# Graph attention layer with edge softmax, scatter aggregation and feed-forward network

A Trainium2 kernel in raw Bass, and a series of changes to it. Each change is traced through the code, then its result is given.

Four stages run in turn: edge scores in `score_stage`, a softmax over edges in `softmax_stage`, weighted messages scattered into `agg_dram` in `message_stage`, and normalisation with a feed-forward network in `node_stage`. Each stage gives each engine it uses its own instruction stream, and the streams are ordered by semaphores; in the steps over groups the counts come from `times` and `use`. `node_stage` works through 98 groups of 512 rows. Rings of 8 `xt`, 4 `z`, 2 `zn` and 2 `o` buffers let the sync, Pool, scalar, tensor and vector engines work on different groups in one step. In PSUM, `FF` takes four banks, `T` is the first two of them, and the two `Y` tensors take the other four.

## The inputs

The reference program's inputs, by name, type and shape:

~~~text
x: float32 [50000, 256]
src: int32 [12500]
dst: int32 [12500]
L0_gnn_Wq: float32 [256, 256]
L0_gnn_Wk: float32 [256, 256]
L0_gnn_Wv: float32 [256, 256]
L0_gnn_Wo_w: float32 [256, 256]
L0_gnn_Wo_b: float32 [256]
L0_gnn_ln1_g: float32 [256]
L0_gnn_ln1_b: float32 [256]
L0_gnn_ln2_g: float32 [256]
L0_gnn_ln2_b: float32 [256]
L0_gnn_ffn_w1: float32 [256, 512]
L0_gnn_ffn_b1: float32 [512]
L0_gnn_ffn_w2: float32 [512, 256]
L0_gnn_ffn_b2: float32 [256]
~~~

## The kernel

This version passes the check below. Parts that the changes do not touch are left out, as marked.

~~~python
import numpy as np
import concourse.bass as bass
from concourse import mybir
from contextlib import ExitStack
N, E, D, H, F = 50000, 12500, 256, 8, 512
P = 128
KD = D // P
KF = F // P
HD = D // H
SCALE = HD ** -0.5
LN_EPS = 1e-5
SUM_EPS = 1e-8
GT = 4
GR = GT * P
EG = -(-E // GR)
EP = EG * GR
SC = P // H
SE = EP // SC
NG = -(-N // GR)
NFILL = 2 * EG
FR = -(-N // (P * NFILL))
NP = P * NFILL * FR
SKIP = 1 << 17
# ... lines 24 to 26 left out
ACT = mybir.ActivationFunctionType
ALU = mybir.AluOpType
AX = mybir.AxisListType
# ... lines 30 to 34 left out
    def exists(self, n):
        return self.i is not None or 0 <= self.c < n
    def times(self, k, extra=0):
        return k * self.c + extra if self.i is None else self.i * (k * self.unroll) + (k * self.c + extra)
    def after(self, k):
        assert self.i is None or self.c >= k
        return self.c >= k
    def use(self, ring, k=1, extra=0):
        c = self.c // ring + 1
        return k * c + extra if self.i is None else self.i * (k * (self.unroll // ring)) + (k * c + extra)
def pipeline(engine, first, last, lo, hi, unroll, body):
    for c in range(first, lo):
        body(Step(c))
    with engine.Fori(0, (hi - lo) // unroll) as i:
        for k in range(unroll):
            body(Step(lo + k, i, unroll))
    for c in range(hi, last):
        body(Step(c))
# ... lines 53 to 55 left out
def score_stage(nc, x, ends_cols, wq, wk, wv, wo_b, vt, score_dram, agg_dram):
    with ExitStack() as ctx:
        def sb(name, shape, dt=f32):
            return ctx.enter_context(nc.sbuf_tensor(name, shape, dt))
        def sem(name):
            return ctx.enter_context(nc.semaphore(name))
# ... lines 62 to 83 left out
        T = ctx.enter_context(nc.psum_tensor("a_T", [P, KD, GR], f32))
        Q = ctx.enter_context(nc.psum_tensor("a_Q", [P, KD, GR], f32))
        K = ctx.enter_context(nc.psum_tensor("a_K", [P, KD, GR], f32))
        V0 = ctx.enter_context(nc.psum_tensor("a_V0", [P, GR], f32))
        S = ctx.enter_context(nc.psum_tensor("a_S", [P, GR], f32))
        V = [V0[:, :], K[:, 0, :]]
# ... lines 90 to 103 left out
        FIRST, LO, HI = -4, 2, 2 + (EG - 6) // 4 * 4
        with nc.Block() as block:
            @block.sync
            def _(sp):
                sp.dma_start(idx[:], ends_cols).then_inc(idx_in, 16)
                for raw, w in zip(w_raw, (wq, wk, wv)):
                    sp.dma_start(raw, w.rearrange("(k p) n -> p k n", p=P)).then_inc(w_in, 16)
                def step(s):
                    if s.exists(EG):
                        sp.wait_ge(s_out, s.times(1, 1))
                        sp.dma_start(score_dram[:, bass.ds(s.times(GR), GR)], score[s.c % 2][:])\
                          .then_inc(stored[s.c % 2], 16)
                pipeline(sp, 0, EG, LO, HI, 4, step)
                for r in range(2):
                    sp.wait_ge(stored[r], 16 * ((EG + 1 - r) // 2))
                sp.wait_ge(filled, 16 * NFILL)
            @block.gpsimd
            def _(pool):
# ... lines 122 to 133 left out
                def step(s):
                    g = s + 4
                    if g.exists(EG):
                        r = g.c % 4
                        for side in range(2):
                            if g.after(4):
                                pool.wait_ge(h_done[side], g.times(1, -3))
                        nc.gpsimd.tensor_copy(idx_now[g.c % 4][:], idx[:, bass.ds(g.times(2 * GT), 2 * GT)]).then_inc(idx_set, 1)
                        hold(pool, idx_set, g.times(1, 1), pool_passed)
                        for side in range(2):
                            for j in range(GT):
                                nc.gpsimd.indirect_dma_start(
                                    xg[side][r][:, j, :], None, x,
                                    bass.IndirectOffsetOnAxis(idx_now[g.c % 4][:, side * GT + j:side * GT + j + 1], 0),
                                ).then_inc(gathered[side][r], 16)
                    g = s + 2
                    if g.exists(EG):
                        r = g.c % 2
                        hold(pool, mv_done, g.times(1, 1), pool_passed)
                        nc.gpsimd.tensor_scalar(nmean[:, r], mv[:, r, :, :, 0], -1.0, 0.0, ALU.mult, ALU.add)
                        nc.gpsimd.tensor_scalar(veps[:, r], mv[:, r, :, :, 1], 1.0, LN_EPS, ALU.mult, ALU.add)\
                            .then_inc(veps_done, 1)
                        pool.wait_ge(veps_done, g.times(1, 1))
                        nc.gpsimd.tensor_tensor(rstd[:, r], veps[:, r], mhalf[:], ALU.pow).then_inc(rstd_done, 1)
                        pool.wait_ge(rstd_done, g.times(1, 1))
                        nc.gpsimd.tensor_tensor(nmr[:, r], nmean[:, r], rstd[:, r], ALU.mult)\
                            .then_inc(nmr_done, 1)
                pipeline(pool, FIRST, EG, LO, HI, 4, step)
            @block.vector
            def _(dve):
# ... lines 164 to 166 left out
                for n in range(3):
                    dve.wait_ge(w_hi_done, n + 1)
                    nc.vector.tensor_tensor(w_lo[n][:], w_raw[n], w_hi[n][:].bitcast(f32), ALU.subtract)\
                        .then_inc(w_split, 1)
                def step(s):
                    g = s + 2
                    if g.exists(EG):
# ... lines 174 to 194 left out
                    if g.exists(EG):
                        for side in range(2):
                            for c in range(KD):
                                dve.wait_ge(hi_done[side], g.times(KD, c + 1))
                                nc.vector.tensor_tensor(ht_lo[side][:, c, :], T[:, c, :],
                                                        ht_hi[side][:, c, :].bitcast(f32), ALU.subtract)\
                                    .then_inc(lo_done[side], 1)
                pipeline(dve, FIRST, EG, LO, HI, 4, step)
            @block.scalar
            def _(act):
                act.dma_start(bias_row[:], wo_b.broadcast_to([P, D])).then_inc(bias_in, 16)
                act.wait_ge(bias_in, 16)
                act.wait_ge(w_split, 3)
                table = agg_dram.rearrange("(n p r) d -> n p r d", n=NFILL, p=P)
                def step(s):
                    if s.exists(EG):
                        for n in range(NFILL // EG):
# ... lines 212 to 214 left out
                        for c in range(KD):
                            act.wait_ge(k_done, s.times(KD, c + 1))
                            if s.after(1):
                                act.wait_ge(prod_done, s.times(KD, c - 1))
                            nc.scalar.copy(ksb[:, c, :], K[:, c, :]).then_inc(k_out, 1)
                    g = s + 1
                    def high_part(side):
                        for c in range(KD):
                            act.wait_ge(t_done[side], g.times(1, 1))
                            nc.scalar.copy(ht_hi[side][:, c, :], T[:, c, :]).then_inc(hi_done[side], 1)
                    if g.exists(EG):
                        high_part(0)
                    if s.exists(EG):
                        for c in range(KD):
                            act.wait_ge(v_done, s.times(KD, c + 1))
                            nc.scalar.copy(vt[:, c, bass.ds(s.times(GR), GR)], V[c]).then_inc(v_out, 1)
                    if g.exists(EG):
                        high_part(1)
                    if s.exists(EG):
                        act.wait_ge(s_done, s.times(1, 1))
                        if s.after(2):
                            act.wait_ge(stored[s.c % 2], (s + -2).use(2, 16))
                        nc.scalar.mul(score[s.c % 2][:], S[0:H, :], SCALE).then_inc(s_out, 1)
                    g = s + 2
                    if g.exists(EG):
                        r = g.c % 2
                        act.wait_ge(nmr_done, g.times(1, 1))
                        act.wait_ge(rstd_done, g.times(1, 1))
                        for side in range(2):
                            if g.after(1):
                                act.wait_ge(t_done[side], g.times(1))
                            act.wait_ge(gathered[side][g.c % 4], g.use(4, 16 * GT))
                            for j in range(GT):
                                ins = nc.scalar.activation(h[side][:, j, :], xg[side][g.c % 4][:, j, :], ACT.Relu,
# ... lines 249 to 252 left out
            def _(pe):
# ... lines 254 to 261 left out
                def transpose(g, side):
                    pe.wait_ge(h_done[side], g.times(1, 1))
                    if side == 1:
                        pe.wait_ge(lo_done[0], g.times(KD, KD))
                    elif g.after(1):
                        pe.wait_ge(lo_done[1], g.times(KD))
                    for j in range(GT):
                        for k in range(KD):
                            ins = nc.tensor.transpose(T[:, k, j * P:(j + 1) * P],
                                                      h[side][:, j, k * P:(k + 1) * P], ident[:])
                    ins.then_inc(t_done[side], 1)
                def step(s):
                    g = s + 1
                    if s.exists(EG):
                        pe.wait_ge(lo_done[0], s.times(KD, KD))
                        if s.after(1):
                            pe.wait_ge(prod_done, s.times(KD))
                        for c in range(KD):
                            project(Q[:, c, :], 0, 0, c).then_inc(q_done, 1)
                        pe.wait_ge(lo_done[1], s.times(KD, KD))
                        if s.after(1):
                            pe.wait_ge(v_out, s.times(KD))
# ... lines 284 to 302 left out
def softmax_stage(nc, dst_windows, score_dram, alpha_dram, cont_dram):
    with ExitStack() as ctx:
        def sb(name, shape, dt=f32):
            return ctx.enter_context(nc.sbuf_tensor(name, shape, dt))
        def sem(name):
            return ctx.enter_context(nc.semaphore(name))
# ... lines 309 to 318 left out
        row_ps = ctx.enter_context(nc.psum_tensor("b_row_ps", [P, 2, P], f32))
        col_ps = ctx.enter_context(nc.psum_tensor("b_col_ps", [P, 512], f32))
# ... lines 321 to 324 left out
        with nc.Block() as block:
            @block.gpsimd
            def _(pool):
                nc.gpsimd.memset(ident[:], 0.0).then_inc(consts, 1)
                nc.gpsimd.memset(one[:], 1.0).then_inc(consts, 1)
                pool.wait_ge(consts, 2)
                nc.gpsimd.affine_select(out=ident[:], in_=ident[:], compare_op=ALU.not_equal, fill=1.0, base=0,
                                        pattern=[[-1, P]], channel_multiplier=1).then_inc(consts, 1)
# ... lines 333 to 370 left out
            @block.scalar
            def _(act):
                act.wait_ge(dve_done, marks["shifted"])
                nc.scalar.activation(weight[:], score[:], ACT.Exp).then_inc(exp_done, 1)
            @block.tensor
            def _(pe):
                pe.wait_ge(consts, 3)
                for number, (out, back) in enumerate(((fwd, 0), (run, 1), (fwd, 0), (run, 1))):
                    last = out[:, 0:1] if back else out[:, SE - 1:SE]
                    pe.wait_ge(dve_done, marks["scan", number])
                    nc.tensor.matmul(row_ps[0:1, 0, :], last, ident[:], start=True, stop=True)
                    nc.tensor.matmul(row_ps[0:1, 1, :], ends[:, back:back + 1], ident[:], start=True, stop=True)\
                        .then_inc(rows_done, 1)
                    pe.wait_ge(dve_done, marks["carry", number])
                    nc.tensor.matmul(col_ps[:, 0:1], carry[0:1, back:back + P], one[:], start=True, stop=True)\
                        .then_inc(col_done, 1)
            @block.sync
            def _(sp):
                sp.dma_start(score[:], score_dram.rearrange("h (c e) -> (h c) e", c=SC)).then_inc(loaded, 16)
                sp.dma_start(dst[:], dst_windows).then_inc(loaded, 16)
                sp.wait_ge(dve_done, marks["cont"])
                sp.dma_start(cont_dram.rearrange("o (c e) -> (o c) e", c=SC), cont[0:SC, 0:SE]).then_inc(stored, 16)
                sp.wait_ge(dve_done, marks["alpha"])
                sp.dma_start(alpha_dram.rearrange("h (c e) -> (h c) e", c=SC), weight[:]).then_inc(stored, 16)
                sp.wait_ge(stored, 32)
def message_stage(nc, dst_cols, next_cols, wo, wo_b, vt, alpha_dram, cont_dram, agg_dram):
    with ExitStack() as ctx:
        def sb(name, shape, dt=f32):
            return ctx.enter_context(nc.sbuf_tensor(name, shape, dt))
        def sem(name):
            return ctx.enter_context(nc.semaphore(name))
# ... lines 402 to 412 left out
        A = [ctx.enter_context(nc.psum_tensor(f"c_A{r}", [P, KD, GR], f32)) for r in range(2)]
        Y = [ctx.enter_context(nc.psum_tensor(f"c_Y{r}", [P, GT, D], f32)) for r in range(2)]
# ... lines 415 to 420 left out
        FIRST, LO, HI = -1, 3, EG - 2
        with nc.Block() as block:
            @block.sync
            def _(sp):
                sp.dma_start(dst[:], dst_cols).then_inc(loaded, 16)
                sp.dma_start(nxt[:], next_cols).then_inc(loaded, 16)
                sp.dma_start(w[:], wo.rearrange("(k p) n -> p k n", p=P)).then_inc(loaded, 16)
                sp.dma_start(bias_row[:], wo_b.broadcast_to([P, D])).then_inc(loaded, 16)
                def step(s):
                    g = s + 1
                    if g.exists(EG):
                        r = g.c % 2
                        if g.after(2):
                            sp.wait_ge(total_done, g.times(KD, -KD))
                        sp.dma_start(alpha[r][:], alpha_dram[:, bass.ds(g.times(GR), GR)]).then_inc(group_in[r], 16)
                        sp.dma_start(cont[r][:], cont_dram[:, bass.ds(g.times(GR), GR)].broadcast_to([P, GR]))\
                          .then_inc(group_in[r], 16)
                pipeline(sp, FIRST, EG, LO, HI, 2, step)
            @block.tensor
            def _(pe):
                pe.wait_ge(consts, 3)
                pe.wait_ge(loaded, 64)
                def step(s):
                    g = s + 1
                    if g.exists(EG):
                        r = g.c % 2
                        pe.wait_ge(group_in[r], g.use(2, 32))
                        if g.after(2):
                            pe.wait_ge(msg_done, g.times(KD, -KD))
                        for c in range(KD):
                            nc.tensor.matmul(A[r][:, c, :], spread[:, c, :], alpha[r][:], start=True, stop=True)\
                                .then_inc(a_done, 1)
                    if s.exists(EG):
                        r = s.c % 2
                        pe.wait_ge(total_done, s.times(KD, KD))
                        if s.after(2):
                            pe.wait_ge(rows_done, s.times(1, -1))
                        for j in range(GT):
                            for k in range(KD):
                                ins = nc.tensor.matmul(Y[r][:, j, :], total[r][:, k, j * P:(j + 1) * P], w[:, k, :],
                                                       start=(k == 0), stop=(k == KD - 1))
                        ins.then_inc(y_done, 1)
                pipeline(pe, FIRST, EG, LO, HI, 2, step)
            @block.vector
            def _(dve):
                dve.wait_ge(loaded, 64)
                nc.vector.tensor_tensor(same[:], dst[:], nxt[:], ALU.is_equal).then_inc(same_done, 1)
                dve.wait_ge(same_done, 1)
                nc.vector.scalar_tensor_tensor(row_of[:], same[:], float(SKIP), dst[:], ALU.mult, ALU.add)\
                    .then_inc(index_done, 1)
                def step(s):
                    if s.exists(EG):
                        r = s.c % 2
                        dve.wait_ge(group_in[r], s.use(2, 32))
                        if s.after(2):
                            dve.wait_ge(y_done, s.times(1, -1))
                        for c in range(KD):
                            dve.wait_ge(a_done, s.times(KD, c + 1))
                            nc.vector.tensor_tensor(msg[r][:, c, :], A[r][:, c, :],
                                                    vt[:, c, bass.ds(s.times(GR), GR)], ALU.mult).then_inc(msg_done, 1)
                        for c in range(KD):
                            dve.wait_ge(msg_done, s.times(KD, c + 1))
                            if s.after(1):
                                dve.wait_ge(total_done, s.times(KD, c - 1))
                            before = total[1 - r][:, c, GR - 1:GR] if s.after(1) else 0.0
                            nc.vector.tensor_tensor_scan(total[r][:, c, :], cont[r][:], msg[r][:, c, :], before,
                                                         ALU.mult, ALU.add).then_inc(total_done, 1)
                    g = s + -1
                    if g.exists(EG):
                        r = g.c % 2
                        dve.wait_ge(y_done, g.times(1, 1))
                        if g.after(2):
                            dve.wait_ge(scattered[r], (g + -2).use(2, 16 * GT))
                        nc.vector.tensor_tensor(rows[r][:], Y[r][:], bias_row[:].rearrange("p (j d) -> p j d", j=1)
                                                .broadcast_to([P, GT, D]), ALU.add).then_inc(rows_done, 1)
                pipeline(dve, 0, EG + 1, LO, HI, 2, step)
            @block.gpsimd
            def _(pool):
                nc.gpsimd.memset(spread[:], 1.0).then_inc(consts, 1)
                pool.wait_ge(consts, 1)
                nc.gpsimd.affine_select(out=spread[:], in_=spread[:], compare_op=ALU.is_ge, fill=0.0, base=0,
                                        pattern=[[P, KD], [1, P]], channel_multiplier=-HD).then_inc(consts, 1)
                pool.wait_ge(consts, 2)
                nc.gpsimd.affine_select(out=spread[:], in_=spread[:], compare_op=ALU.is_ge, fill=0.0, base=HD - 1,
                                        pattern=[[-P, KD], [-1, P]], channel_multiplier=HD).then_inc(consts, 1)
                pool.wait_ge(index_done, 1)
                def step(s):
                    if s.exists(EG):
                        r = s.c % 2
                        pool.wait_ge(rows_done, s.times(1, 1))
                        nc.gpsimd.tensor_copy(row_now[r][:], row_of[:, bass.ds(s.times(GT), GT)]).then_inc(row_set, 1)
                        hold(pool, row_set, s.times(1, 1), passed)
                        for j in range(GT):
                            nc.gpsimd.indirect_dma_start(
                                agg_dram, bass.IndirectOffsetOnAxis(row_now[r][:, j:j + 1], 0),
                                rows[r][:, j, :], None, bounds_check=N - 1, oob_is_err=False,
                            ).then_inc(scattered[r], 16)
                pipeline(pool, 0, EG, LO, HI, 2, step)
                for r in range(2):
                    pool.wait_ge(scattered[r], 16 * GT * ((EG + 1 - r) // 2))
def node_stage(nc, x, given, w1, w2, out, agg_dram):
    with ExitStack() as ctx:
        def sb(name, shape, dt=f32):
            return ctx.enter_context(nc.sbuf_tensor(name, shape, dt))
        def sem(name):
            return ctx.enter_context(nc.semaphore(name))
        def psum(name, shape):
            return ctx.enter_context(nc.psum_tensor(name, shape, f32))
        XR, ZR, NR = 8, 4, 4
# ... lines 530 to 532 left out
        g1_col, b1_col, fb1_col = sb("d_g1_col", [P, KD]), sb("d_b1_col", [P, KD]), sb("d_fb1_col", [P, KF])
        g2_row, b2_wide = sb("d_g2_row", [P, D]), sb("d_b2_wide", [P, GT, D])
        res_col = sb("d_res_col", [P, KD])
        ident = sb("d_ident", [P, P])
        mhalf = sb("d_mhalf", [P, GT])
        xt = [sb(f"d_x{r}", [P, GT, D]) for r in range(XR)]
        z = [sb(f"d_z{r}", [P, GT, D]) for r in range(ZR)]
        zn = [sb(f"d_zn{r}", [P, GT, D]) for r in range(2)]
        zt_hi, zt_lo = sb("d_zt_hi", [P, KD, GR], f32r), sb("d_zt_lo", [P, KD, GR], f32r)
        act_hi, act_lo = sb("d_act_hi", [P, KF, GR], f32r), sb("d_act_lo", [P, KF, GR], f32r)
        ut = sb("d_ut", [P, KD, GR])
        o = [sb(f"d_o{r}", [P, GT, D]) for r in range(2)]
        norm = {n: dict(stats=sb(f"d_stats_{n}", [P, NR, GT, 6]), mv=sb(f"d_mv_{n}", [P, NR, GT, 2]),
                        veps=sb(f"d_veps_{n}", [P, NR, GT]), rstd=sb(f"d_rstd_{n}", [P, NR, GT]),
                        nmean=sb(f"d_nmean_{n}", [P, NR, GT]), nmr=sb(f"d_nmr_{n}", [P, NR, GT]), stats_done=sem(f"d_stats_done_{n}"),
                        mv_done=sem(f"d_mv_done_{n}"), veps_done=sem(f"d_veps_done_{n}"),
                        rstd_done=sem(f"d_rstd_done_{n}"), nmr_done=sem(f"d_nmr_done_{n}")) for n in "xzy"}
        FF = psum("d_F", [P, KF, GR])
        T = FF[:, 0:KD, :]
        Y = [psum(f"d_Y{r}", [P, GT, D]) for r in range(2)]
        w_in, consts, prep, bias_ps = sem("d_w_in"), sem("d_consts"), sem("d_prep"), sem("d_bias_ps")
        x_in = [sem(f"d_x_in{r}") for r in range(XR)]
        b2_in = [sem(f"d_b2_in{r}") for r in range(XR)]
        agg_in = [sem(f"d_agg_in{r}") for r in range(ZR)]
        stored = [sem(f"d_stored{r}") for r in range(2)]
        h_done, zn_done = sem("d_h_done"), sem("d_zn_done")
        t_done, hi_done, lo_done = sem("d_t_done"), sem("d_hi_done"), sem("d_lo_done")
        f_done, gelu_done, ghi_done, glo_done = sem("d_f_done"), sem("d_gelu_done"), sem("d_ghi_done"), sem("d_glo_done")
        ut_done = sem("d_ut_done")
        ffn_done, centred, o_done = sem("d_ffn_done"), sem("d_centred"), sem("d_o_done")
        passed, pool_passed = sem("d_passed"), sem("d_pool_passed")
        v = given
        vectors = ((g1_col, v["g1_col"]), (b1_col, v["b1_col"]), (fb1_col, v["fb1_col"]),
                   (g2_row, v["g2"].broadcast_to([P, D])),
                   (b2_wide, v["b2"].rearrange("o (j d) -> o j d", j=1).broadcast_to([P, GT, D])),
                   (res_col, v["fb2_col"]))
        N_IN = 16 * (2 + len(vectors))
        FIRST, LAST = -6, NG + 1
        PREP = 8
        def rows_of(table, g):
            at = g.times(GR) if g.i is not None or g.c < NG - 1 else N - GR
            return table[bass.ds(at, GR), :].rearrange("(p j) d -> p j d", j=GT)
        with nc.Block() as block:
            @block.sync
            def _(sp):
                sp.dma_start(w1_raw[:], w1.rearrange("(k p) n -> p k n", p=P)).then_inc(w_in, 16)
                sp.dma_start(w2_raw[:], w2.rearrange("(k p) n -> p k n", p=P)).then_inc(w_in, 16)
                for to, of in vectors:
                    sp.dma_start(to[:], of).then_inc(w_in, 16)
                def step(s):
                    g = s + 6
                    if g.exists(NG):
                        if g.after(XR):
                            sp.wait_ge(o_done, g.times(1, 1 - XR))
                        sp.dma_start(xt[g.c % XR][:], rows_of(x, g)).then_inc(x_in[g.c % XR], 16)
                    g = s + -1
                    if g.exists(NG):
                        sp.wait_ge(o_done, g.times(1, 1))
                        if g.i is None and g.c == NG - 1:
                            sp.wait_ge(stored[(g.c - 1) % 2], (g + -1).use(2, 16))
                        sp.dma_start(rows_of(out, g), o[g.c % 2][:]).then_inc(stored[g.c % 2], 16)
                for s in range(FIRST, LAST):
                    step(Step(s))
                for r in range(2):
                    sp.wait_ge(stored[r], 16 * ((NG + 1 - r) // 2))
            @block.gpsimd
            def _(pool):
                nc.gpsimd.memset(ident[:], 0.0).then_inc(consts, 1)
                nc.gpsimd.memset(mhalf[:], -0.5).then_inc(consts, 1)
                pool.wait_ge(consts, 2)
                nc.gpsimd.affine_select(out=ident[:], in_=ident[:], compare_op=ALU.not_equal, fill=1.0, base=0,
                                        pattern=[[-1, P]], channel_multiplier=1).then_inc(consts, 1)
                pool.wait_ge(w_in, N_IN)
                def scales(n, g):
                    q, r = norm[n], g.c % NR
                    hold(pool, q["mv_done"], g.times(1, 1), pool_passed)
                    if n != "y":
                        nc.gpsimd.tensor_scalar(q["nmean"][:, r], q["mv"][:, r, :, 0], -1.0, 0.0, ALU.mult, ALU.add)
                    nc.gpsimd.tensor_scalar(q["veps"][:, r], q["mv"][:, r, :, 1], 1.0, LN_EPS, ALU.mult, ALU.add)\
                        .then_inc(q["veps_done"], 1)
                    pool.wait_ge(q["veps_done"], g.times(1, 1))
                    nc.gpsimd.tensor_tensor(q["rstd"][:, r], q["veps"][:, r], mhalf[:], ALU.pow)\
                        .then_inc(q["rstd_done"], 1)
                    if n != "y":
                        pool.wait_ge(q["rstd_done"], g.times(1, 1))
                        nc.gpsimd.tensor_tensor(q["nmr"][:, r], q["nmean"][:, r], q["rstd"][:, r], ALU.mult)\
                            .then_inc(q["nmr_done"], 1)
                def step(s):
                    g = s + 3
                    if g.exists(NG):
                        pool.wait_ge(h_done, g.times(1, 1))
                        pool.dma_start(z[g.c % ZR][:], rows_of(agg_dram, g), accum_op=ALU.add)\
                            .then_inc(agg_in[g.c % ZR], 16)
                        pool.dma_start(xt[g.c % XR][:], b2_wide[:], accum_op=ALU.add).then_inc(b2_in[g.c % XR], 16)
                    g = s + 4
                    if g.exists(NG):
                        scales("x", g)
                    g = s + -1
                    if g.exists(NG):
                        scales("y", g)
                    g = s + 2
                    if g.exists(NG):
                        scales("z", g)
                for s in range(FIRST, LAST):
                    step(Step(s))
            @block.vector
            def _(dve):
                n = [0]
                def done(ins):
                    n[0] += 1
                    ins.then_inc(prep, 1)
                    dve.wait_ge(prep, n[0])
                dve.wait_ge(w_in, N_IN)
                dve.wait_ge(bias_ps, 1)
                done(nc.vector.tensor_tensor(fb1_col[:], fb1_col[:], FF[:, 0, 0:KF], ALU.add))
                for k in range(KD):
                    done(nc.vector.tensor_scalar(w1_raw[:, k, :], w1_raw[:, k, :], g1_col[:, k:k + 1], None, ALU.mult))
                done(nc.vector.tensor_copy(w1_hi[:], w1_raw[:]))
                done(nc.vector.tensor_tensor(w1_lo[:], w1_raw[:], w1_hi[:].bitcast(f32), ALU.subtract))
                done(nc.vector.tensor_copy(w2_hi[:], w2_raw[:]))
                done(nc.vector.tensor_tensor(w2_lo[:], w2_raw[:], w2_hi[:].bitcast(f32), ALU.subtract))
                done(nc.vector.tensor_tensor(res_col[:], res_col[:], b1_col[:], ALU.add))
                def statistics(name, g, t):
                    q, r = norm[name], g.c % NR
                    for j in range(GT):
                        nc.vector.bn_stats(q["stats"][:, r, j, :], t[:, j, :]).then_inc(q["stats_done"], 1)
                    hold(dve, q["stats_done"], g.times(GT, GT), passed)
                    for j in range(GT):
                        ins = nc.vector.bn_aggr(q["mv"][:, r, j, :], q["stats"][:, r, j, :])
                    ins.then_inc(q["mv_done"], 1)
                def low_part(s, c):
                    dve.wait_ge(ghi_done, s.times(KF, c + 1))
                    nc.vector.tensor_tensor(act_lo[:, c, :], FF[:, c, :], act_hi[:, c, :].bitcast(f32),
                                            ALU.subtract).then_inc(glo_done, 1)
                def step(s):
                    y = s + -1
                    q, yr, yn = norm["y"], y.c % 2, y.c % NR
                    if y.exists(NG):
                        dve.wait_ge(ffn_done, y.times(1, 1))
                        statistics("y", y, Y[yr])
                        dve.wait_ge(q["mv_done"], y.times(1, 1))
                        for j in range(GT):
                            nc.vector.scalar_tensor_tensor(Y[yr][:, j, :], Y[yr][:, j, :], q["mv"][:, yn, j, 0:1],
                                                           g2_row[:], ALU.subtract, ALU.mult).then_inc(centred, 1)
                    if s.exists(NG):
                        low_part(s, 0)
                    g = s + 2
                    if g.exists(NG):
                        dve.wait_ge(agg_in[g.c % ZR], g.use(ZR, 16))
                        statistics("z", g, z[g.c % ZR])
                    if s.exists(NG):
                        low_part(s, 1)
                        low_part(s, 2)
                    if y.exists(NG):
                        dve.wait_ge(q["rstd_done"], y.times(1, 1))
                        dve.wait_ge(b2_in[y.c % XR], y.use(XR, 16))
                        dve.wait_ge(centred, y.times(GT, GT))
                        if y.after(2):
                            dve.wait_ge(stored[yr], (y + -2).use(2, 16))
                        for j in range(GT):
                            ins = nc.vector.scalar_tensor_tensor(o[yr][:, j, :], Y[yr][:, j, :], q["rstd"][:, yn, j:j + 1],
                                                                 xt[y.c % XR][:, j, :], ALU.mult, ALU.add)
                        ins.then_inc(o_done, 1)
                    if s.exists(NG):
                        low_part(s, 3)
                    g = s + 1
                    if g.exists(NG):
                        dve.wait_ge(hi_done, g.times(1, 1))
                        nc.vector.tensor_tensor(zt_lo[:], T, zt_hi[:].bitcast(f32), ALU.subtract).then_inc(lo_done, 1)
                    g = s + 5
                    if g.exists(NG):
                        dve.wait_ge(x_in[g.c % XR], g.use(XR, 16))
                        statistics("x", g, xt[g.c % XR])
                for s in range(FIRST, LAST):
                    step(Step(s))
            @block.scalar
            def _(act):
                act.wait_ge(prep, PREP)
                def normalize(name, g, to, of, j, func=ACT.Identity):
                    q, r = norm[name], g.c % NR
                    return nc.scalar.activation(to[:, j, :], of[:, j, :], func, bias=q["nmr"][:, r, j:j + 1],
                                                scale=q["rstd"][:, r, j:j + 1])
                def step(s):
                    def norm_z(tiles):
                        g = s + 1
                        if g.exists(NG):
                            if 0 in tiles:
                                act.wait_ge(norm["z"]["nmr_done"], g.times(1, 1))
                                if g.after(2):
                                    act.wait_ge(t_done, g.times(1, -1))
                            for j in tiles:
                                ins = normalize("z", g, zn[g.c % 2], z[g.c % ZR], j)
                            if GT - 1 in tiles:
                                ins.then_inc(zn_done, 1)
                    def norm_x(tiles):
                        g = s + 4
                        if g.exists(NG):
                            if 0 in tiles:
                                act.wait_ge(norm["x"]["nmr_done"], g.times(1, 1))
                            for j in tiles:
                                ins = normalize("x", g, z[g.c % ZR], xt[g.c % XR], j, ACT.Relu)
                            if GT - 1 in tiles:
                                ins.then_inc(h_done, 1)
                    def gelu(c):
                        if s.exists(NG):
                            act.wait_ge(f_done, s.times(KF, c + 1))
                            nc.scalar.activation(FF[:, c, :], FF[:, c, :], ACT.Gelu, bias=fb1_col[:, c:c + 1])\
                                .then_inc(gelu_done, 1)
                    def high_part(c):
                        if s.exists(NG):
                            act.wait_ge(gelu_done, s.times(KF, c + 1))
                            nc.scalar.activation(act_hi[:, c, :], FF[:, c, :], ACT.Identity).then_inc(ghi_done, 1)
                    norm_z((0, 1))
                    gelu(0)
                    norm_z((2,))
                    high_part(0)
                    gelu(1)
                    norm_z((3,))
                    high_part(1)
                    gelu(2)
                    norm_x((0,))
                    high_part(2)
                    gelu(3)
                    norm_x((1,))
                    high_part(3)
                    g = s + 1
                    if g.exists(NG):
                        act.wait_ge(t_done, g.times(1, 1))
                        nc.scalar.activation(zt_hi[:], T, ACT.Identity).then_inc(hi_done, 1)
                    norm_x((2, 3))
                    if g.exists(NG):
                        act.wait_ge(lo_done, g.times(1, 1))
                        for k in range(KD):
                            nc.scalar.activation(ut[:, k, :], T[:, k, :], ACT.Identity, bias=res_col[:, k:k + 1],
                                                 scale=g1_col[:, k:k + 1]).then_inc(ut_done, 1)
                for s in range(FIRST, LAST):
                    step(Step(s))
            @block.tensor
            def _(pe):
                pe.wait_ge(w_in, N_IN)
                for c in range(KF):
                    for k in range(KD):
                        ins = nc.tensor.matmul(FF[:, 0, c:c + 1], w1_raw[:, k, c * P:(c + 1) * P], b1_col[:, k:k + 1],
                                               start=(k == 0), stop=(k == KD - 1))
                ins.then_inc(bias_ps, 1)
                pe.wait_ge(consts, 3)
                pe.wait_ge(prep, PREP)
                def step(s):
                    out = Y[s.c % 2]
                    if s.exists(NG):
                        pe.wait_ge(lo_done, s.times(1, 1))
                        for c in range(KF):
                            if c < KD:
                                pe.wait_ge(ut_done, s.times(KD, c + 1))
                            elif s.after(1):
                                pe.wait_ge(glo_done, s.times(KF, c + 1 - KF))
                            for k in range(KD):
                                for p, (w, a) in enumerate(((w1_hi, zt_hi), (w1_hi, zt_lo), (w1_lo, zt_hi))):
                                    ins = nc.tensor.matmul(FF[:, c, :], w[:, k, c * P:(c + 1) * P], a[:, k, :],
                                                           start=(k == 0 and p == 0), stop=(k == KD - 1 and p == 2))
                            ins.then_inc(f_done, 1)
                        if s.after(2):
                            pe.wait_ge(o_done, s.times(1, -1))
                        pe.wait_ge(ut_done, s.times(KD, KD))
                        for j in range(GT):
                            for k in range(KD):
                                nc.tensor.matmul(out[:, j, k * P:(k + 1) * P], ut[:, k, j * P:(j + 1) * P], ident[:],
                                                 is_transpose=True, start=(j % 2 == 0 and k == 0), stop=False,
                                                 skip_group_check=True)
                    g = s + 1
                    if g.exists(NG):
                        pe.wait_ge(zn_done, g.times(1, 1))
                        if g.after(1):
                            pe.wait_ge(glo_done, g.times(KF, KD - KF))
                        for j in range(GT):
                            for k in range(KD):
                                ins = nc.tensor.transpose(T[:, k, j * P:(j + 1) * P],
                                                          zn[g.c % 2][:, j, k * P:(k + 1) * P], ident[:])
                        ins.then_inc(t_done, 1)
                    if s.exists(NG):
                        for c in range(KF):
                            pe.wait_ge(glo_done, s.times(KF, c + 1))
                            for j in range(GT):
                                for a, w in ((act_hi, w2_hi), (act_lo, w2_hi), (act_hi, w2_lo)):
                                    ins = nc.tensor.matmul(out[:, j, :], a[:, c, j * P:(j + 1) * P], w[:, c, :],
                                                           start=False, stop=(c == KF - 1 and w is w2_lo),
                                                           skip_group_check=True)
                        ins.then_inc(ffn_done, 1)
                for s in range(FIRST, LAST):
                    step(Step(s))
def program(nc, x, ends_cols, dst_row_cols, next_cols, dst_windows, wq, wk, wv, wo, wo_b, g2, b2,
            g1_col, b1_col, fb1_col, fb2_col, w1, w2, out):
    with ExitStack() as ctx:
        score_dram = nc.dram_tensor("score_scratch", [H, EP], f32).ap()
        alpha_dram = nc.dram_tensor("alpha_scratch", [H, EP], f32).ap()
        cont_dram = nc.dram_tensor("cont_scratch", [1, EP], f32).ap()
        agg_dram = nc.dram_tensor("agg_scratch", [NP, D], f32).ap()
        with nc.sbuf_tensor("vt", [P, KD, EP], f32) as vt:
            score_stage(nc, x, ends_cols, wq, wk, wv, wo_b, vt, score_dram, agg_dram)
# ... lines 832 to 835 left out
def kernel(**inputs):
# ... lines 837 to 850 left out
    L = "L0_gnn_"
# ... lines 852 to 865 left out
    for name, a in arrays.items():
        a = _np.ascontiguousarray(a)
        host[f"in_{name}"] = a
        args[name] = nc.dram_tensor(f"in_{name}", a.shape, _mybir.dt.from_np(a.dtype), kind="ExternalInput").ap()
    args["out"] = nc.dram_tensor("out_0", (N, D), _mybir.dt.float32, kind="ExternalOutput").ap()
# ... lines 871 to 874 left out
~~~

## The check

Each version is built for the chip and then run in the instruction-level simulator with its race detector on. The run must end, and the outputs must be finite and agree with the reference within bounds. A version can fail by a data race (a PSUM bank conflict among them), a semaphore race, a deadlock, NaN or inf, wrong values, a read of memory that it has not written, or a refusal by the build. The simulator fills memory that was never written with NaN and refuses most reads of bytes that still belong to an earlier tile.

## Change 1, to the kernel above

~~~diff
--- before.py
+++ after.py
@@ -539,6 +539,7 @@
         z = [sb(f"d_z{r}", [P, GT, D]) for r in range(ZR)]
         zn = [sb(f"d_zn{r}", [P, GT, D]) for r in range(2)]
         zt_hi, zt_lo = sb("d_zt_hi", [P, KD, GR], f32r), sb("d_zt_lo", [P, KD, GR], f32r)
+        act_full = sb("d_act", [P, KF, GR])
         act_hi, act_lo = sb("d_act_hi", [P, KF, GR], f32r), sb("d_act_lo", [P, KF, GR], f32r)
         ut = sb("d_ut", [P, KD, GR])
         o = [sb(f"d_o{r}", [P, GT, D]) for r in range(2)]
@@ -662,7 +663,7 @@
                     ins.then_inc(q["mv_done"], 1)
                 def low_part(s, c):
                     dve.wait_ge(ghi_done, s.times(KF, c + 1))
-                    nc.vector.tensor_tensor(act_lo[:, c, :], FF[:, c, :], act_hi[:, c, :].bitcast(f32),
+                    nc.vector.tensor_tensor(act_lo[:, c, :], act_full[:, c, :], act_hi[:, c, :].bitcast(f32),
                                             ALU.subtract).then_inc(glo_done, 1)
                 def step(s):
                     y = s + -1
@@ -698,7 +699,7 @@
                     g = s + 1
                     if g.exists(NG):
                         dve.wait_ge(hi_done, g.times(1, 1))
-                        nc.vector.tensor_tensor(zt_lo[:], T, zt_hi[:].bitcast(f32), ALU.subtract).then_inc(lo_done, 1)
+                        nc.vector.tensor_tensor(zt_lo[:], T[:], zt_hi[:].bitcast(f32), ALU.subtract).then_inc(lo_done, 1)
                     g = s + 5
                     if g.exists(NG):
                         dve.wait_ge(x_in[g.c % XR], g.use(XR, 16))
@@ -736,12 +737,14 @@
                     def gelu(c):
                         if s.exists(NG):
                             act.wait_ge(f_done, s.times(KF, c + 1))
-                            nc.scalar.activation(FF[:, c, :], FF[:, c, :], ACT.Gelu, bias=fb1_col[:, c:c + 1])\
+                            if s.after(1):
+                                act.wait_ge(glo_done, s.times(KF, c + 1 - KF))
+                            nc.scalar.activation(act_full[:, c, :], FF[:, c % 2, :], ACT.Gelu, bias=fb1_col[:, c:c + 1])\
                                 .then_inc(gelu_done, 1)
                     def high_part(c):
                         if s.exists(NG):
                             act.wait_ge(gelu_done, s.times(KF, c + 1))
-                            nc.scalar.activation(act_hi[:, c, :], FF[:, c, :], ACT.Identity).then_inc(ghi_done, 1)
+                            nc.scalar.activation(act_hi[:, c, :], act_full[:, c, :], ACT.Identity).then_inc(ghi_done, 1)
                     norm_z((0, 1))
                     gelu(0)
                     norm_z((2,))
@@ -758,7 +761,7 @@
                     g = s + 1
                     if g.exists(NG):
                         act.wait_ge(t_done, g.times(1, 1))
-                        nc.scalar.activation(zt_hi[:], T, ACT.Identity).then_inc(hi_done, 1)
+                        nc.scalar.activation(zt_hi[:], T[:], ACT.Identity).then_inc(hi_done, 1)
                     norm_x((2, 3))
                     if g.exists(NG):
                         act.wait_ge(lo_done, g.times(1, 1))
@@ -782,13 +785,11 @@
                     if s.exists(NG):
                         pe.wait_ge(lo_done, s.times(1, 1))
                         for c in range(KF):
-                            if c < KD:
-                                pe.wait_ge(ut_done, s.times(KD, c + 1))
-                            elif s.after(1):
-                                pe.wait_ge(glo_done, s.times(KF, c + 1 - KF))
+                            if s.after(1) or c >= 2:
+                                pe.wait_ge(gelu_done, s.times(KF, c - 1))
                             for k in range(KD):
                                 for p, (w, a) in enumerate(((w1_hi, zt_hi), (w1_hi, zt_lo), (w1_lo, zt_hi))):
-                                    ins = nc.tensor.matmul(FF[:, c, :], w[:, k, c * P:(c + 1) * P], a[:, k, :],
+                                    ins = nc.tensor.matmul(FF[:, c % 2, :], w[:, k, c * P:(c + 1) * P], a[:, k, :],
                                                            start=(k == 0 and p == 0), stop=(k == KD - 1 and p == 2))
                             ins.then_inc(f_done, 1)
                         if s.after(2):
@@ -803,7 +804,8 @@
                     if g.exists(NG):
                         pe.wait_ge(zn_done, g.times(1, 1))
                         if g.after(1):
-                            pe.wait_ge(glo_done, g.times(KF, KD - KF))
+                            pe.wait_ge(lo_done, g.times(1))
+                            pe.wait_ge(ut_done, g.times(KD))
                         for j in range(GT):
                             for k in range(KD):
                                 ins = nc.tensor.transpose(T[:, k, j * P:(j + 1) * P],
~~~

The GELU result moves from `FF` into a new SBUF buffer `act_full`, the first FFN matmuls alternate between `FF[:, 0, :]` and `FF[:, 1, :]`, and the waits around `FF` and `T` are replaced. Two things are to be checked: whether each transpose into `T` starts only after `gelu` has read the `FF` columns it overwrites, and whether matmuls into `FF[:, c % 2, :]` start only after `ut` has been computed from `T`.

`T = FF[:, 0:KD, :]` covers banks 0 and 1, and `FF[:, c % 2, :]` now writes those banks too. In step s the transposes for group s + 1 wait for `zn_done`, for `lo_done` at s + 1 and for `ut_done` at 2s + 2. The last `gelu_done` wait before them is 4s + 2, and the scalar stream raises `zn_done` before `gelu(2)`. So nothing holds the transposes until `gelu(2)` and `gelu(3)` have read. This place is open from step 0.

The second place is reached earlier in step 0. For group 0 the scalar engine waits for `lo_done` at 1, then reads `T[:, k, :]` into `ut`. The tensor engine also waits for `lo_done` at 1. With c = 0 and `s.after(1)` false it skips the `gelu_done` wait, and this loop no longer waits for `ut_done`. Its first matmul can write bank 0 while `ut` is being read from bank 0. The Trainium skill's page "PSUM — Partial Sum Buffer" says that the hardware does not arbitrate such a pair.

Verdict: it fails with a data race.

Result: the version failed with a data race.

~~~text
PsumBankConflict: PSUM bank conflict (core 0): PE WRITE(d_F) and the earlier Activation READ(d_F) both use PSUM bank 0, partitions 0-31, and nothing orders them: the earlier instruction is Activation instruction #499 and engine PE is only synchronized with Activation instructions through #496. Two engines may not access one 2048-byte PSUM bank within the same 32-partition quadrant at the same time, reads included and whether or not their bytes overlap (here partitions 0-127 on Activation and 0-127 on PE): the bank is one single-ported RAM per partition and the hardware does not arbitrate. On trn2 the NEFF runs to completion and NRT reports TRAINIUM_NC_ERROR_TYPE_PSUM_COLLISION (NRT_EXEC_COMPLETED_WITH_ERR, code 1004), a colliding read can return corrupted data and a colliding Activation or DVE write is mostly dropped; measured for every pairing of a PE write, an Activation read or write and a DVE read or write in one block, clean across quadrants and across banks. Order the two with a semaphore wait, or put them on different banks. (neuron-cc's scheduler fences such pairs, in a pass concourse does not run; Tile serializes the accesses to each PSUM bank.)
[cut]
~~~

## Change 2, to the kernel above

This one passes the check and is taken as given; a later change starts from it.

~~~diff
--- before.py
+++ after.py
@@ -758,7 +758,7 @@
                     g = s + 1
                     if g.exists(NG):
                         act.wait_ge(t_done, g.times(1, 1))
-                        nc.scalar.activation(zt_hi[:], T, ACT.Identity).then_inc(hi_done, 1)
+                        nc.scalar.activation(zt_hi[:], T[:], ACT.Identity).then_inc(hi_done, 1)
                     norm_x((2, 3))
                     if g.exists(NG):
                         act.wait_ge(lo_done, g.times(1, 1))
~~~

## Change 3, to the kernel above

~~~diff
--- before.py
+++ after.py
@@ -567,7 +567,7 @@
                    (b2_wide, v["b2"].rearrange("o (j d) -> o j d", j=1).broadcast_to([P, GT, D])),
                    (res_col, v["fb2_col"]))
         N_IN = 16 * (2 + len(vectors))
-        FIRST, LAST = -6, NG + 1
+        FIRST, LO, HI, LAST = -6, 3, NG - 7, NG + 1
         PREP = 8
         def rows_of(table, g):
             at = g.times(GR) if g.i is not None or g.c < NG - 1 else N - GR
@@ -591,8 +591,7 @@
                         if g.i is None and g.c == NG - 1:
                             sp.wait_ge(stored[(g.c - 1) % 2], (g + -1).use(2, 16))
                         sp.dma_start(rows_of(out, g), o[g.c % 2][:]).then_inc(stored[g.c % 2], 16)
-                for s in range(FIRST, LAST):
-                    step(Step(s))
+                pipeline(sp, FIRST, LAST, LO, HI, 8, step)
                 for r in range(2):
                     sp.wait_ge(stored[r], 16 * ((NG + 1 - r) // 2))
             @block.gpsimd
@@ -633,8 +632,7 @@
                     g = s + 2
                     if g.exists(NG):
                         scales("z", g)
-                for s in range(FIRST, LAST):
-                    step(Step(s))
+                pipeline(pool, FIRST, LAST, LO, HI, 8, step)
             @block.vector
             def _(dve):
                 n = [0]
@@ -703,8 +701,7 @@
                     if g.exists(NG):
                         dve.wait_ge(x_in[g.c % XR], g.use(XR, 16))
                         statistics("x", g, xt[g.c % XR])
-                for s in range(FIRST, LAST):
-                    step(Step(s))
+                pipeline(dve, FIRST, LAST, LO, HI, 8, step)
             @block.scalar
             def _(act):
                 act.wait_ge(prep, PREP)
@@ -765,8 +762,7 @@
                         for k in range(KD):
                             nc.scalar.activation(ut[:, k, :], T[:, k, :], ACT.Identity, bias=res_col[:, k:k + 1],
                                                  scale=g1_col[:, k:k + 1]).then_inc(ut_done, 1)
-                for s in range(FIRST, LAST):
-                    step(Step(s))
+                pipeline(act, FIRST, LAST, LO, HI, 8, step)
             @block.tensor
             def _(pe):
                 pe.wait_ge(w_in, N_IN)
@@ -818,8 +814,7 @@
                                                            start=False, stop=(c == KF - 1 and w is w2_lo),
                                                            skip_group_check=True)
                         ins.then_inc(ffn_done, 1)
-                for s in range(FIRST, LAST):
-                    step(Step(s))
+                pipeline(pe, FIRST, LAST, LO, HI, 8, step)
 def program(nc, x, ends_cols, dst_row_cols, next_cols, dst_windows, wq, wk, wv, wo, wo_b, g2, b2,
             g1_col, b1_col, fb1_col, fb2_col, w1, w2, out):
     with ExitStack() as ctx:
~~~

All five engines of `node_stage` now run steps 3 to `NG - 8` in a hardware loop unrolled by eight through `pipeline`, with the remaining steps unrolled as before. Two things are to be checked: whether every looped step names only existing groups and leaves the tail group of `rows_of` outside the loop, and whether ring slots and the counts from `times` and `use` repeat correctly with an unroll of 8.

`pipeline` runs c = 3 to 10 in (91 - 3) // 8 = 11 trips, which are steps 3 to 90 of NG = 98 groups. The furthest look-ahead is the load at `s + 6`, group 96 in step 90. The furthest look-back is `s + -1`, group 2 in step 3. So `exists`, always true for a looped step, names real groups, and the last looped load ends at row 49664 of 50000. Group 97, placed at `N - GR`, is first reached in step 91, which is unrolled. The assertion in `after` holds: `g.after(XR)` sees c of at least 9, and `y.after(2)` sees at least 2.

In trip i a step stands for group 8i + c. The rings have 8, 4 or 2 slots, all divisors of 8, so `g.c % XR`, `g.c % ZR` and `yr` name the right slot on every trip. `times(k, extra)` gives 8ki + kc + extra, the unrolled count. `use` adds 1, 2 or 4 uses per trip, exactly the growth of (8i + c) // ring. Every wait keeps its unrolled value.

Verdict: it passes the check.

Result: the version passed the check.

## Change 4, on top of change 2

~~~diff
--- before.py
+++ after.py
@@ -539,6 +539,7 @@
         z = [sb(f"d_z{r}", [P, GT, D]) for r in range(ZR)]
         zn = [sb(f"d_zn{r}", [P, GT, D]) for r in range(2)]
         zt_hi, zt_lo = sb("d_zt_hi", [P, KD, GR], f32r), sb("d_zt_lo", [P, KD, GR], f32r)
+        act_full = sb("d_act", [P, KF, GR])
         act_hi, act_lo = sb("d_act_hi", [P, KF, GR], f32r), sb("d_act_lo", [P, KF, GR], f32r)
         ut = sb("d_ut", [P, KD, GR])
         o = [sb(f"d_o{r}", [P, GT, D]) for r in range(2)]
@@ -547,8 +548,7 @@
                         nmean=sb(f"d_nmean_{n}", [P, NR, GT]), nmr=sb(f"d_nmr_{n}", [P, NR, GT]), stats_done=sem(f"d_stats_done_{n}"),
                         mv_done=sem(f"d_mv_done_{n}"), veps_done=sem(f"d_veps_done_{n}"),
                         rstd_done=sem(f"d_rstd_done_{n}"), nmr_done=sem(f"d_nmr_done_{n}")) for n in "xzy"}
-        FF = psum("d_F", [P, KF, GR])
-        T = FF[:, 0:KD, :]
+        T, FF = psum("d_T", [P, KD, GR]), psum("d_F", [P, 2, GR])
         Y = [psum(f"d_Y{r}", [P, GT, D]) for r in range(2)]
         w_in, consts, prep, bias_ps = sem("d_w_in"), sem("d_consts"), sem("d_prep"), sem("d_bias_ps")
         x_in = [sem(f"d_x_in{r}") for r in range(XR)]
@@ -662,7 +662,7 @@
                     ins.then_inc(q["mv_done"], 1)
                 def low_part(s, c):
                     dve.wait_ge(ghi_done, s.times(KF, c + 1))
-                    nc.vector.tensor_tensor(act_lo[:, c, :], FF[:, c, :], act_hi[:, c, :].bitcast(f32),
+                    nc.vector.tensor_tensor(act_lo[:, c, :], act_full[:, c, :], act_hi[:, c, :].bitcast(f32),
                                             ALU.subtract).then_inc(glo_done, 1)
                 def step(s):
                     y = s + -1
@@ -698,7 +698,7 @@
                     g = s + 1
                     if g.exists(NG):
                         dve.wait_ge(hi_done, g.times(1, 1))
-                        nc.vector.tensor_tensor(zt_lo[:], T, zt_hi[:].bitcast(f32), ALU.subtract).then_inc(lo_done, 1)
+                        nc.vector.tensor_tensor(zt_lo[:], T[:], zt_hi[:].bitcast(f32), ALU.subtract).then_inc(lo_done, 1)
                     g = s + 5
                     if g.exists(NG):
                         dve.wait_ge(x_in[g.c % XR], g.use(XR, 16))
@@ -736,12 +736,14 @@
                     def gelu(c):
                         if s.exists(NG):
                             act.wait_ge(f_done, s.times(KF, c + 1))
-                            nc.scalar.activation(FF[:, c, :], FF[:, c, :], ACT.Gelu, bias=fb1_col[:, c:c + 1])\
+                            if s.after(1):
+                                act.wait_ge(glo_done, s.times(KF, c + 1 - KF))
+                            nc.scalar.activation(act_full[:, c, :], FF[:, c % 2, :], ACT.Gelu, bias=fb1_col[:, c:c + 1])\
                                 .then_inc(gelu_done, 1)
                     def high_part(c):
                         if s.exists(NG):
                             act.wait_ge(gelu_done, s.times(KF, c + 1))
-                            nc.scalar.activation(act_hi[:, c, :], FF[:, c, :], ACT.Identity).then_inc(ghi_done, 1)
+                            nc.scalar.activation(act_hi[:, c, :], act_full[:, c, :], ACT.Identity).then_inc(ghi_done, 1)
                     norm_z((0, 1))
                     gelu(0)
                     norm_z((2,))
@@ -782,13 +784,11 @@
                     if s.exists(NG):
                         pe.wait_ge(lo_done, s.times(1, 1))
                         for c in range(KF):
-                            if c < KD:
-                                pe.wait_ge(ut_done, s.times(KD, c + 1))
-                            elif s.after(1):
-                                pe.wait_ge(glo_done, s.times(KF, c + 1 - KF))
+                            if s.after(1) or c >= 2:
+                                pe.wait_ge(gelu_done, s.times(KF, c - 1))
                             for k in range(KD):
                                 for p, (w, a) in enumerate(((w1_hi, zt_hi), (w1_hi, zt_lo), (w1_lo, zt_hi))):
-                                    ins = nc.tensor.matmul(FF[:, c, :], w[:, k, c * P:(c + 1) * P], a[:, k, :],
+                                    ins = nc.tensor.matmul(FF[:, c % 2, :], w[:, k, c * P:(c + 1) * P], a[:, k, :],
                                                            start=(k == 0 and p == 0), stop=(k == KD - 1 and p == 2))
                             ins.then_inc(f_done, 1)
                         if s.after(2):
~~~

`T` and a two-bank `FF` become separate PSUM tensors, the GELU result goes to a new SBUF buffer `act_full`, and the first FFN matmuls wait on `gelu_done`. Two things are to be checked: whether `FF[:, c % 2, :]` and `act_full[:, c, :]` are rewritten only after their last readers finish, and whether the kept `glo_done` wait still holds transposes until `zt_lo` and `ut` have been computed from `T`.

`low_part` and `high_part` now read `act_full`, which leaves `gelu(c)` as the reader of `FF[:, c % 2, :]`. The matmuls for c wait for `gelu_done` at 4s + c - 1. That count is `gelu(c - 2)` of step s for c = 2 and 3, and `gelu(2)` or `gelu(3)` of step s - 1 for c = 0 and 1, each the previous user of the bank. In step 0 the earlier reader is the bias sum, which `prep` at 8 covers. Before rewriting `act_full[:, c, :]`, `gelu` waits for `glo_done` at 4(s - 1) + c + 1. The subtraction that raises it had waited for `ghi_done`, so both readers are finished.

`T` has banks of its own, read for `zt_hi`, `zt_lo` and `ut`. Before the transposes for group s + 1, the tensor step has waited for `lo_done` at s + 1 and `ut_done` at 2s + 2. The first covers `zt_lo` and, through `hi_done`, `zt_hi`; the second covers both `ut` columns. The kept `glo_done` wait at 4s + 2 comes on top of these.

Verdict: it passes the check.

Result: the version passed the check.

## Change 5, on top of change 4

~~~diff
--- before.py
+++ after.py
@@ -803,7 +803,8 @@
                     if g.exists(NG):
                         pe.wait_ge(zn_done, g.times(1, 1))
                         if g.after(1):
-                            pe.wait_ge(glo_done, g.times(KF, KD - KF))
+                            pe.wait_ge(lo_done, g.times(1))
+                            pe.wait_ge(ut_done, g.times(KD))
                         for j in range(GT):
                             for k in range(KD):
                                 ins = nc.tensor.transpose(T[:, k, j * P:(j + 1) * P],
~~~

Before the transposes into `T`, the tensor engine now waits on `lo_done` and `ut_done` of the previous group in place of `glo_done`. Two things are to be checked: whether these two counts cover every read of the previous group's `T`, and whether no other buffer, such as `zt_hi`, `ut` or `FF`, relied on the removed `glo_done` wait for its ordering.

The previous group's `T` is read by the scalar copy into `zt_hi`, the vector subtraction into `zt_lo`, and two scalar activations into `ut`. `lo_done` rises once per group, so `g.times(1)` = g counts groups 0 to g - 1. Each subtraction had waited for `hi_done`, so the copy is finished as well. `ut_done` rises KD = 2 times per group, and `g.times(KD)` = 2g includes both activations of group g - 1. All reads are covered.

The removed wait stood ahead of the transposes, which write only `T` and raise `t_done`. The new `zt_hi` waits for that `t_done`, and the new `zt_lo` and `ut` follow through `hi_done` and `lo_done`. The matmuls and transposes reading the old values stand earlier in the tensor stream, and the Trainium skill's page "TensorE: Matmul & The Clock Gate" says that matmuls complete in program order. `FF` is a separate tensor whose matmuls in `step` wait for `gelu_done` wherever an earlier `gelu` has read the bank. The second matmuls keep their own `glo_done` waits at 4s + c + 1 for `act_hi` and `act_lo`.

Verdict: it passes the check.

Result: the version passed the check.

## Change 6, on top of change 3

~~~diff
--- before.py
+++ after.py
@@ -651,7 +651,7 @@
                 done(nc.vector.tensor_tensor(w2_lo[:], w2_raw[:], w2_hi[:].bitcast(f32), ALU.subtract))
                 done(nc.vector.tensor_tensor(res_col[:], res_col[:], b1_col[:], ALU.add))
                 def statistics(name, g, t):
-                    q, r = norm[name], g.c % NR
+                    q, r = norm[name], g.c % 2
                     for j in range(GT):
                         nc.vector.bn_stats(q["stats"][:, r, j, :], t[:, j, :]).then_inc(q["stats_done"], 1)
                     hold(dve, q["stats_done"], g.times(GT, GT), passed)
~~~

`statistics` now picks its slot in `stats` and `mv` as `g.c % 2` where it used `g.c % NR`. Two things are to be checked: whether the `mv` slot written for a group is the slot that `scales` and the centring step read for that group, and whether a slot of `stats` or `mv` is rewritten only after the earlier group's readers have finished.

`statistics` writes group g to slot g % 2, while `scales` reads `mv` at `g.c % NR` and the centring reads it at `yn`, both modulo 4. Groups 0 and 1 agree. Group 2 is written to slot 0 and read from slot 2, which no `bn_aggr` writes, so this place is a fault. Its first read is in `scales("x", 2)`, which hands `hold` the `mv_done` count 3, raised by group 2's last `bn_aggr`. The fault below is met at that group's first `bn_aggr`, which is earlier.

`stats` is written and read by the vector engine alone, but `mv` crosses to Pool. In step -4 `scales("x", 0)` reads slot 0 for `nmean`. In step -3 the vector engine takes group 2 and `bn_aggr` writes slot 0. Up to there its group work depends on `x_in` and its own `stats_done`, and loads below group 8 wait for nothing. Its first wait that follows from Pool's scales is `agg_in[0]`, in step -2. Nothing orders Pool's read of slot 0 before that write.

Verdict: it fails with a data race.

Result: the version failed with a data race.

~~~text
RaceCondition: Single-core race (core 0)
WRITE(d_mv_x) without proper synchronization with prior op READ(d_mv_x) which is Pool instruction #471, but this WRITE is only synchronized with Pool instructions through #467.
Prior Instruction I-3603 :  PL TensorScalarPtr out=[dt.float32@d_nmean_x_set:[[16, 128], [1, 4]]] in=[dt.float32@d_mv_x_set:[[32, 128], [2, 4]], -1, 0] op0=AluOpType.mult reverse0=False op1=AluOpType.add reverse1=False apply_transpose=False is_tensor_scalar_addr=False is_scalar_tensor_tensor=False is_tensor_tensor_scan=False negate_second_output=False 
Current Instruction I-4167 : DVE BNStatsAggregate out=[dt.float32@d_mv_x_set:[[32, 128], [1, 2]]] in=[dt.float32@d_stats_x_set:[[96, 128], [1, 6]]] 
~~~

## Change 7, to the kernel above

~~~diff
--- before.py
+++ after.py
@@ -567,7 +567,7 @@
                    (b2_wide, v["b2"].rearrange("o (j d) -> o j d", j=1).broadcast_to([P, GT, D])),
                    (res_col, v["fb2_col"]))
         N_IN = 16 * (2 + len(vectors))
-        FIRST, LAST = -6, NG + 1
+        FIRST, LO, HI, LAST = -6, 3, NG - 7, NG + 1
         PREP = 8
         def rows_of(table, g):
             at = g.times(GR) if g.i is not None or g.c < NG - 1 else N - GR
@@ -591,8 +591,7 @@
                         if g.i is None and g.c == NG - 1:
                             sp.wait_ge(stored[(g.c - 1) % 2], (g + -1).use(2, 16))
                         sp.dma_start(rows_of(out, g), o[g.c % 2][:]).then_inc(stored[g.c % 2], 16)
-                for s in range(FIRST, LAST):
-                    step(Step(s))
+                pipeline(sp, FIRST, LAST, LO, HI, 8, step)
                 for r in range(2):
                     sp.wait_ge(stored[r], 16 * ((NG + 1 - r) // 2))
             @block.gpsimd
~~~

Only the sync engine of `node_stage` now runs its middle steps in a hardware loop unrolled by eight, while the other four engines keep their fully unrolled steps. Two things are to be checked: whether the looped waits on `o_done` and the slots of `x_in` and `stored` match the unrolled engines' counts, and whether every looped step loads and stores existing groups at the offsets `rows_of` gives elsewhere.

The vector engine raises `o_done` once per group. The looped load of group g = 8i + c waits for `g.times(1, 1 - XR)` = g - 7, which says that group g - 8, the slot's previous owner, has been through its final read of `xt`. The store waits for g + 1. Rings of 8 and 2 divide the unroll, so each trip uses the same slots in the same order. Every load adds 16 to `x_in[g % 8]`, matching the vector waits of 16 * (g // 8 + 1). Every store adds 16 to `stored[g % 2]`, matching `(y + -2).use(2, 16)`.

The loop runs 88 / 8 = 11 trips, steps 3 to 90, loading groups 9 to 96 and storing groups 2 to 89, all below 98. `rows_of` starts at 4096i + 512c, at most 49152, the unrolled row for group 96. Group 97 is loaded in step 91 and stored in step 98, both unrolled, so it takes `N - GR` and the extra `stored` wait at 784. Each `stored` slot ends at 16 * 49, as the closing waits require.

Verdict: it passes the check.

Result: the version passed the check.
